# A change to a kernel

A Trainium2 kernel in raw Bass. Each change is traced through the code before it is run; then its result is given, and at the end why.

## The inputs

The reference program's inputs, by name, type and shape:

~~~text
x: float32 [12500, 64]
src: int32 [400000]
dst: int32 [400000]
edge_attr_32: float32 [400000, 32]
L0_gnn_u: float32 [16, 32]
L0_gnn_W1: float32 [192, 64]
L0_gnn_b1: float32 [64]
L0_gnn_W2: float32 [160, 64]
L0_gnn_b2: float32 [64]
L1_gnn_W1: float32 [64, 64]
L1_gnn_b1: float32 [64]
L1_gnn_We1: float32 [32, 64]
L1_gnn_be1: float32 [64]
L1_gnn_bias1: float32 [64]
L1_gnn_W2: float32 [64, 64]
L1_gnn_b2: float32 [64]
L1_gnn_We2: float32 [32, 64]
L1_gnn_be2: float32 [64]
L1_gnn_bias2: float32 [64]
L1_gnn_g1: float32 [64]
L1_gnn_beta1: float32 [64]
L1_gnn_g2: float32 [64]
L1_gnn_beta2: float32 [64]
~~~

## The kernel

This version passes the check below. Parts that the changes do not touch are left out, as marked.

~~~python
import concourse.bass as bass
from concourse import mybir
from contextlib import ExitStack
N, E, P, F, C, G = 12500, 400000, 128, 64, 32, 32
TILES = E // P
S = 5
STEPS = TILES // S
NB = -(-N // P)
NPAD = NB * P
GB = 7
NG = NB // GB
GW = GB * F
REST = N - (NB - 1) * P
STACK = 3
W0 = F + C
CAT = F + C + 2
ROWS = 125
PER = TILES // ROWS
EPS = 1e-5
HALF = P // 2
WM = 16
MW = E // WM
MOB = -(-MW // P)
MC = 5
MZERO = MOB * P - 1
WA = 64
AW = E // WA
AOB = 50
AZERO = AOB * P - 1
AOP = AOB // 2
AB = AOB + NB
AP_ = AB // 2
UNITS = (STEPS + 1) // 2
CYCLE = 16
CU = CYCLE // 2
CYCLES = STEPS // CYCLE
BUILD = AP_ // 2
HOT = 8
BATCH = 4
PAIR_BATCHES = P // BATCH
QH = NB // 2
def build(nc, a, out):
    fp32, i32, bf16 = mybir.dt.float32, mybir.dt.int32, mybir.dt.bfloat16
    ALU, ACT, AX = mybir.AluOpType, mybir.ActivationFunctionType, mybir.AxisListType
    ctx = ExitStack()
    with ctx:
        def sb(name, shape, dt=fp32):
            return ctx.enter_context(nc.sbuf_tensor(name, shape, dt))
        def sem(name):
            return ctx.enter_context(nc.semaphore(name))
        def dram(name, shape, dt=fp32):
            return nc.dram_tensor(name, shape, dt).ap()
        b_tab = dram("b_tab", (NPAD, W0))
        a_tab = dram("a_tab", (NPAD, F))
        src_rows = dram("src_rows", (AW, WA), i32)
        q_tab = dram("q_tab", (E, W0))
# ... lines 57 to 61 left out
        along = sb("along", [P, P])
# ... lines 63 to 143 left out
        stage = arena(0, (2, 2, NB, P), bf16)
# ... lines 145 to 148 left out
        hot_lo = edge_area(0, (2, HOT, P), bf16)
        hot_hi = edge_area(2 * HOT * P * 2, (2, HOT, NB), bf16)
# ... lines 151 to 157 left out
        before, shift, wrap = (over_area(n * P * 4, (P,)) for n in range(3))
# ... lines 159 to 164 left out
        at = 50176
# ... lines 166 to 175 left out
        at = 87808
# ... lines 177 to 179 left out
        a_back = arena(at + 2560, (2, F))
        a_carry_in = arena(at + 3072, (2, F))
        cat = arena(at + 3584, (2, CAT))
        cat_t = arena(at + 4368, (2 * P,), fp32, CAT)
        pair_out = arena(at + 5392, (2, F))
        square = arena(at + 5904, (2, F))
        total = arena(at + 6416, (2 * F,))
        square_total = arena(at + 6928, (2 * F,))
        rest = arena(at + 7440, (2, F))
        shift_t = arena(at + 7952, (P,), fp32, F)
        gain_t = arena(at + 8464, (1,), fp32, F)
        last_sum = arena(0, (2 * GB, F))
        last_square = [arena(n * 2 * GW * 4, (2 * GB, F)) for n in (1, 2)]
        psum = ctx.enter_context(nc.psum_tensor("psum", [P, 8, 512], fp32))
        stat_ps = psum[:, 7, :]
        along_ps = psum[:, 6, 0:P]
        ends_ps = psum[:, 6, :]
        def wide_ps(h):
            return psum[:, 2 * h:2 * h + 2, :].rearrange("p h n -> p (h n)")
        glob_ps = psum[:, 5, :]
        weights_in = sem("weights_in")
        firsts_in = sem("firsts_in")
        xt_in = [sem(f"xt_in{h}") for h in range(2)]
        tile_rows_in = [sem(f"tile_rows_in{h}") for h in range(2)]
        a_out = [sem(f"a_out{h}") for h in range(2)]
        b_out = [sem(f"b_out{h}") for h in range(2)]
        src_in = sem("src_in")
        src_turned_made = sem("src_turned_made")
        src_out = sem("src_out")
        dst_in = sem("dst_in")
        dst_padded = sem("dst_padded")
# ... lines 211 to 245 left out
        hot_made = sem("hot_made")
        built = sem("built")
        kept = sem("kept")
        adj_out = [sem(f"adj_out{h}") for h in range(2)]
# ... lines 250 to 312 left out
        class Count:
            def __init__(self, engine, own):
                self.engine, self.own, self.base, self.n = engine, own, 0, 0
            def note(self, ins):
                ins.then_inc(self.own, 1)
                self.n += 1
            def wait(self):
                self.engine.wait_ge(self.own, self.base + self.n)
            def link(self, ins):
                self.note(ins)
                self.wait()
        def wait(engine, on, value):
            if not isinstance(value, int) or value > 0:
                engine.wait_ge(on, value)
        def over(row, shape, axis):
            return row.unsqueeze(axis).to_broadcast(shape)
        def some(at, n):
            return slice(at, at + n) if isinstance(at, int) else bass.ds(at, n)
        def counted_loop(engine, count, begin, end, body):
            before_n = count.n
            body(begin)
            per = count.n - before_n
            origin = count.n
            with engine.Fori(begin + 1, end) as i:
                count.base, count.n = i * per + (origin - (begin + 1) * per), 0
                body(i)
            assert count.n == per, (count.n, per)
            count.base, count.n = 0, origin + (end - begin - 1) * per
        def first_pair(l):
            return (pair_out if l == 0 else conv[:, 0:2, :]).rearrange("p b f -> p (b f)")
        def last_pair(l):
            return (pair_out if l == 0 else conv[:, NB - 2:NB, :]).rearrange("p b f -> p (b f)")
        block = ctx.enter_context(nc.Block())
        @block.sync
        def _(sp):
# ... lines 348 to 369 left out
            for to, of in loads:
                sp.dma_start(to, of).then_inc(weights_in, 16)
            assert len(loads) == N_WEIGHTS
            def store_ab(g):
                h = g % 2
                at = slice(g * GB * P, (g + 1) * GB * P)
                sp.wait_ge(ab_kept, g + 1)
                sp.dma_start(b_tab[at, :].rearrange("(b p) f -> p b f", p=P), b_stage[:, h, :, :]).then_inc(b_out[h], 16)
                sp.dma_start(a_tab[at, :].rearrange("(b p) f -> p b f", p=P), a_stage[:, h, :, :]).then_inc(a_out[h], 16)
            def load_xt(to, g, used):
                if g >= 2:
                    sp.wait_ge(used, g - 1)
                sp.dma_start(to[0:F, g % 2, :], a["x_t"][:, g * GB * P:(g + 1) * GB * P]).then_inc(xt_in[g % 2], 16)
            for g in range(NG):
                load_xt(pre_xt, g, ab_done)
# ... lines 385 to 387 left out
            def load_unit(n0, us, one=False):
                k = slice(1, 2) if one else slice(0, 2)
                at = slice(0, 1) if one else some(n0, 2)
                sp.dma_start(index[:, us, k, :], a["src_steps"][at, :, :].rearrange("k p s -> p k s"))\
                    .then_inc(index_in[us], 16)
                sp.dma_start(eat[:, us, k, :, :], a["edge_t_steps"][at, :, :, :].rearrange("k c n e -> c k n e"))\
                    .then_inc(eat_in[us], 16)
            for u in range(3):
                load_unit(STEPS - 2 - 2 * u, u)
            sp.wait_ge(src_turned_made, 1)
            sp.dma_start(src_rows.rearrange("(q c) e -> q (c e)", q=ROWS),
                         src_turned.rearrange("p n s e -> p (n s e)")).then_inc(src_out, 16)
            sp.wait_ge(conts_kept, 1)
            sp.dma_start(m_cont[0:1], zero[0:1, 0:1]).then_inc(conts_out, 16)
            sp.dma_start(a_cont[0:1], zero[0:1, 0:1]).then_inc(conts_out, 16)
            sp.dma_start(m_cont[1:1 + NB * P].rearrange("(b p) -> b p", p=P), cont_t[:, 0, :]).then_inc(conts_out, 16)
            sp.dma_start(m_cont[1 + NB * P:1 + MOB * P].rearrange("(b p) -> b p", p=P), cont_t[:, 1, :]).then_inc(conts_out, 16)
            sp.dma_start(a_cont[1:1 + AOB * P].rearrange("(b p) -> b p", p=P), cont_t[0:AOB, 2, :]).then_inc(conts_out, 16)
            def store_pair(q, h):
                sp.wait_ge(kept, q * (2 * PAIR_BATCHES) + 2 * PAIR_BATCHES)
                for of in range(2):
                    sp.dma_start(adj[of][some(q, 1), :, :].rearrange("k p n -> (k p) n"),
                                 stage[:, h, of, :, :].rearrange("p n c -> p (n c)")).then_inc(adj_out[h], 16)
            q_windows = q_tab.rearrange("(w i) f -> w (i f)", i=WM)
            units_of = ((0, 1), (1, 2, 3), (3, 4), (4, 5, 6), (6, 7))
            def load_over(c, n):
                b = c * MC + n
                wait(sp, m_turned, b + (0 if n == 0 else -2 if n == 1 else -1))
                for uu in units_of[n]:
                    sp.wait_ge(q_out[uu % 4], (c * 2 + uu // 4) * 16 + 16)
                sp.nop(nofuse=True)
                sp.dma_start(over_win[n % 2].rearrange("p i f -> p (i f)"), q_windows[some(b * P, P), :])\
                    .then_inc(over_win_in[n], 16)
            def load_cont(b):
                wait(sp, m_scanned, b)
                sp.nop(nofuse=True)
                sp.dma_start(m_contb, m_cont[some(b * P, P)].partition_broadcast(W0)).then_inc(m_contb_in, 16)
            def store_carry(b):
                sp.wait_ge(m_back_kept, b + 1)
                sp.nop(nofuse=True)
                sp.dma_start(m_carry[some(b * P, P), :], m_back).then_inc(m_carry_out, 16)
            def over_unit(c, uu):
# ... lines 430 to 457 left out
            def tile_cycle(c, build_now, built_before):
                for uu in range(CU):
                    u, us = c * CU + uu, uu % 4
                    sp.wait_ge(added, u * 2 + 2)
                    sp.dma_start(q_tab.rearrange("(t p) f -> p t f", p=P)[:, some(u * (2 * S), 2 * S), :],
                                 rows[:, us, :, :, :].rearrange("p k s f -> p (k s) f")).then_inc(q_out[us], 16)
                    if not (isinstance(c, int) and c * CU + uu + 3 >= UNITS):
                        last_one = isinstance(c, int) and c * CU + uu + 3 == UNITS - 1
                        load_unit(c * -CYCLE + (STEPS - 2 - 2 * (uu + 3)), (uu + 3) % 4, last_one)
                    if uu == 4 and build_now:
                        store_pair(c * 2 - 2, 0)
                    if uu == 0 and built_before:
                        store_pair(c * 2 - 3, 1)
                    over_unit(c, uu)
# ... lines 472 to 494 left out
            for h in range(2):
                sp.wait_ge(a_out[h], 16 * NG // 2)
                sp.wait_ge(adj_out[h], 32 * BUILD)
            sp.dma_start(a_node[:, :, :], a_tab.rearrange("(b p) f -> p b f", p=P)).then_inc(a_node_in, 16)
            for u in range(4):
# ... lines 500 to 508 left out
                def load_contb(i, l=l):
                    if not (isinstance(i, int) and i == 0):
                        sp.wait_ge(a_scanned, i + l * AOP)
                    elif l == 0:
                        sp.wait_ge(x1_split, NG)
                    else:
                        sp.wait_ge(a_scanned, AOP)
                    sp.dma_start(a_contb[:, :], a_cont[some(i * (2 * P), 2 * P)].partition_broadcast(F))\
                        .then_inc(a_contb_in[l], 16)
                def load_adj(i, l=l):
                    for r in range(4):
                        if not (isinstance(i, int) and i == 0):
                            sp.wait_ge(adj_used[r], i + l * AP_)
                        elif l:
                            sp.wait_ge(adj_used[r], AP_)
                        sp.dma_start(ring[:, r, :, :].rearrange("p n c -> p (n c)"),
                                     adj[r // 2][some(i, 1), :, r % 2 * QH * P:(r % 2 + 1) * QH * P]
                                     .rearrange("k p n -> (k p) n")).then_inc(adj_in[r], 16)
# ... lines 527 to 545 left out
        def _(pool):
# ... lines 547 to 549 left out
            exact = dict(allow_small_or_imprecise_dtypes=True)
            nc.gpsimd.iota(along[:, :], pattern=[[1, P]], base=0, channel_multiplier=0, **exact).then_inc(consts, 1)
            nc.gpsimd.iota(node[:, :], pattern=[[P, NB]], base=0, channel_multiplier=1, **exact).then_inc(consts, 1)
            pool.wait_ge(pool_step, 6)
# ... lines 554 to 573 left out
            def gather_target(c, n):
                pool.wait_ge(over_target_made, c + 1)
                if not (isinstance(c, int) and c == 0):
                    pool.wait_ge(targeted, c * MC + (n + 1 - MC))
                pool.nop(nofuse=True)
                nc.gpsimd.indirect_dma_start(
                    a_w[:, n, :], None, a_tab[:, :],
                    bass.IndirectOffsetOnAxis(ap=over_target[:, n:n + 1], axis=0)).then_inc(a_w_in[n], 16)
            def gather_step(c, uu, k):
                us = uu % 4
                if k == 0:
                    use = c * 2 + uu // 4
                    if not (isinstance(use, int) and use == 0):
                        pool.wait_ge(q_out[us], use * 16)
                    pool.wait_ge(index_in[us], use * 16 + 16)
                    pool.nop(nofuse=True)
                for s in range(S):
                    nc.gpsimd.indirect_dma_start(
                        rows[:, us, k, S - 1 - s, :], None, b_tab[:, :],
                        bass.IndirectOffsetOnAxis(ap=index[:, us, 1 - k, s:s + 1], axis=0)).then_inc(rows_in[us][k], 16)
# ... lines 594 to 614 left out
            for h in range(2):
                pool.wait_ge(adj_out[h], 32 * BUILD)
            q_windows = q_tab.rearrange("(w i) f -> w (i f)", i=WM)
            for u in range(4):
                pool.wait_ge(q_out[u], 16 * len(range(u, UNITS, 4)))
            def gather_window(b):
                u = b % 4
                wait(pool, node_summed, b - 3 if b >= 4 else 0)
                nc.gpsimd.indirect_dma_start(
                    win[:, u, :, :].rearrange("p i f -> p (i f)"), None, q_windows,
                    bass.IndirectOffsetOnAxis(ap=m_window[:, b:b + 1], axis=0)).then_inc(win_got[u], 16)
            def gather_carry(b):
                g, q = b // GB, b % GB
                if g >= 2 and q == 0:
                    pool.wait_ge(agg_made, g - 1)
                nc.gpsimd.indirect_dma_start(
                    m_carry_in[:, g % 2, q, :], None, m_carry[:, :],
                    bass.IndirectOffsetOnAxis(ap=m_carried[:, b:b + 1], axis=0)).then_inc(m_carry_in_s[g % 2], 16)
# ... lines 633 to 639 left out
            for l in range(2):
                pool.wait_ge(a_carry_out[l], 16 * AOP)
                for i in range(NB // 2):
                    wait(pool, cat_made, i + l * (NB // 2))
                    for h in range(2):
                        b = 2 * i + h
# ... lines 646 to 654 left out
        def _(pe):
# ... lines 656 to 662 left out
            mm(stat_ps[:, 128:128 + NB], before[:, :], t[0][:, :], start=True, stop=True)
            mm(stat_ps[:, 256:256 + NB], ones[:, :], t[0][:, :], start=True, stop=True).then_inc(prefixed, 1)
            pe.wait_ge(weights_in, 16 * N_WEIGHTS)
            pe.wait_ge(globals_ready, 1)
            mm(glob_ps[:, 0:F], glob_b[:, :], w_glob[0][:, :], start=True, stop=True)
            mm(glob_ps[:, F:2 * F], glob_b[:, :], w_glob[1][:, :], start=True, stop=True).then_inc(globals_ps, 1)
            pe.wait_ge(globals_kept, 1)
            for g in range(NG):
# ... lines 671 to 688 left out
            pe.wait_ge(first_known, 1)
            mm(stat_ps[:, 0:NB], shift[:, :], first[:, 0:NB], start=True, stop=False)
            mm(stat_ps[:, 0:NB], wrap[:, :], first[:, 1:NB + 1], start=False, stop=True).then_inc(last_ps, 1)
            pe.wait_ge(ab_kept, NG)
            def before_add(c, j):
                uu, k = j // 2, j % 2
                us, half = uu % 4, k
                m = c * CYCLE + j
                use = c * 2 + uu // 4
                wait(pe, added, m - 1)
                if k == 0:
                    pe.wait_ge(eat_in[us], use * 16 + 16)
                pe.nop(nofuse=True)
                mm(psum[:, half, 2 * W0:5 * W0], eat[:, us, 1 - k, 0, :], w_edge[:, :], start=True, stop=True)
                mm(psum[:, half, 0:2 * W0], eat[0:2 * C, us, 1 - k, 1, :], w_edge[0:2 * C, W0:3 * W0], start=True, stop=True)\
                    .then_inc(pre_done, 1)
            def build_batches(c, j):
                for d in range(2):
                    n = j * 2 + d
                    s = (c - 1) * (2 * CYCLE) + n
                    pe.wait_ge(hot_made, s + 1)
                    for b in range(2):
                        r = s * 2 + b
                        bank = 2 + 2 * b
                        wait(pe, kept, r * 2 - 2)
                        pe.nop(nofuse=True)
                        for e in range(BATCH):
                            for h in range(2):
                                at = slice(h * HALF, (h + 1) * HALF)
                                one = mm(psum[:, bank + h, e * NB:(e + 1) * NB], hot_lo[at, d, b * BATCH + e, :],
                                         hot_hi[at, d, b * BATCH + e, :], start=True, stop=True)
                        one.then_inc(built, 1)
                    over_turn_at(c, j, d)
            def turn_codes():
                for n in range(2 * AP_):
                    g, q = n // 4, n % 4
                    if n % AP_ == 0:
                        pe.wait_ge(codes_made, n // AP_ + 1)
                    if q == 0 and g >= 2:
                        pe.wait_ge(codes_kept, g - 1)
                    of = (win_lo_f, win_hi_f)[n % 2][:, n // 2 * 2:n // 2 * 2 + 2, :].rearrange("p h e -> p (h e)")
                    one = nc.tensor.transpose(psum[:, 4 + g % 2, q * P:(q + 1) * P], of, ident[:, :])
                    if q == 3:
                        one.then_inc(codes_turned, 1)
                pe.wait_ge(codes_kept, AP_ // 2)
            def over_turn(b, n, part):
                if part == 0:
                    pe.wait_ge(halved, b + 1)
                    wait(pe, m_back_kept, b)
                    pe.nop(nofuse=True)
                for i in range(part * (WM // 4), (part + 1) * (WM // 4)):
                    one = mm(psum[0:W0, 7, 0:P], over_win[n % 2][:, i, :], ident[:, :], start=(i == 0), stop=(i == WM // 2 - 1))
                if part:
                    one.then_inc(m_turned, 1)
            def over_back(b):
                pe.wait_ge(m_scanned, b + 1)
                pe.nop(nofuse=True)
                nc.tensor.transpose(psum[:, 7, 256:256 + W0], m_run, ident[0:W0, 0:W0]).then_inc(m_backed, 1)
            def over_turn_at(c, j, part):
                if j in (2, 5):
                    if not (isinstance(c, int) and c == 0):
                        over_turn(c * MC - 2 + j // 5, 3 + j // 5, part)
                elif j in (8, 11, 14):
                    over_turn(c * MC + (j - 8) // 3, (j - 8) // 3, part)
            def over_back_at(c, j):
                b = c * MC
                if not (isinstance(c, int) and c == 0):
                    if j == 0:
                        over_back(b - 3)
                    elif j in (4, 7):
                        over_back(b - 2 + j // 7)
                if j in (10, 13):
                    over_back(b + (j - 10) // 3)
            def tile_cycle(c, build_now):
                for j in range(CYCLE):
                    if isinstance(c, int) and c * CYCLE + j + 2 >= STEPS:
                        pass
                    elif j + 2 < CYCLE:
                        before_add(c, j + 2)
                    else:
                        before_add(c + 1, j + 2 - CYCLE)
                    if isinstance(c, int) and c == 0 and j == 8:
                        turn_codes()
                    if build_now:
                        build_batches(c, j)
                    else:
                        over_turn_at(c, j, 0)
                        over_turn_at(c, j, 1)
                    over_back_at(c, j)
            before_add(0, 0)
            before_add(0, 1)
            tile_cycle(0, False)
            tile_cycle(1, True)
            with pe.Fori(2, BUILD + 1) as c:
                tile_cycle(c, True)
            tile_cycle(CYCLES - 1, False)
            pe.wait_ge(added, STEPS)
            pe.wait_ge(kept, 4 * PAIR_BATCHES * BUILD)
            over_back(MOB - 4)
            for b in range(MOB - 3, MOB):
                for part in range(2):
                    over_turn(b, b % MC, part)
                over_back(b)
            def node_sums(g):
                if g >= 2:
                    pe.wait_ge(agg_made, g - 1)
                for q in range(GB):
                    b = g * GB + q
                    pe.wait_ge(halved, MOB + b + 1)
                    for i in range(WM // 2):
                        one = mm(wide_ps(g % 2)[:, q * P:q * P + W0], ident[:, :], win[:, b % 4, i, :],
                                 start=(i == 0), stop=(i == WM // 2 - 1))
                    one.then_inc(node_summed, 1)
            def agg_turn(g):
                pe.wait_ge(agg_made, g + 1)
                if g >= 1:
                    pe.wait_ge(agg_t_made, g)
                for q in range(GB):
                    one = nc.tensor.transpose(wide_ps(2)[0:F, q * P:(q + 1) * P], n_sum[:, g % 2, q, 0:F], ident[:, :])
                one.then_inc(agg_turned, 1)
            def node_product(g):
                h = g % 2
                pe.wait_ge(agg_t_made, g + 1)
                if g >= 1:
                    pe.wait_ge(y_made, g)
                pe.wait_ge(xt_in[h], 16 * (NG // 2 + g // 2 + 1))
                for q in range(GB):
                    to = psum[:, 6, q * F:(q + 1) * F]
                    mm(to, agg_t[:, h, q * P:(q + 1) * P], w_2a[:, :], start=True, stop=False)
                    one = mm(to, xt[:, h, q * P:(q + 1) * P], w_2x[:, :], start=False, stop=True)
                one.then_inc(node0_out, 1)
# ... lines 820 to 823 left out
            for l in range(2):
# ... lines 825 to 841 left out
                def turn_out(i, l=l):
                    pe.wait_ge(reduced, i * 2 + 2 + l * (2 * AP_))
                    pe.nop(nofuse=True)
                    for h in range(2):
                        one = nc.tensor.transpose(psum[0:F, 2, h * P:(h + 1) * P], a_sum[:, h, :], ident[:, :])
                    one.then_inc(a_turned, 1)
                def turn_back(i, l=l):
                    pe.wait_ge(a_scanned, i + 1 + l * AOP)
                    if not (isinstance(i, int) and i == 0):
                        pe.wait_ge(a_back_kept, i + l * AOP)
                    pe.nop(nofuse=True)
                    for h in range(2):
                        one = nc.tensor.transpose(psum[:, 3, h * F:(h + 1) * F], a_run[:, h * P:(h + 1) * P],
                                                  ident[0:F, 0:F])
                    one.then_inc(a_backed, 1)
                def turn_cat(n, l=l):
                    pe.wait_ge(cat_made, n + 1 + l * (NB // 2))
                    for h in range(2):
                        one = nc.tensor.transpose(psum[0:CAT, 4, h * P:(h + 1) * P], cat[:, h, :], ident[:, :])
                    one.then_inc(cat_turned, 1)
                def product(n, l=l):
                    pe.wait_ge(cat_t_made, n + 1 + l * (NB // 2))
                    if not (isinstance(n, int) and n == 0):
                        pe.wait_ge(pair_made, n + l * (NB // 2))
                    for h in range(2):
                        one = mm(psum[:, 5, h * F:(h + 1) * F], cat_t[:, h * P:(h + 1) * P], w_cat[l][:, :],
                                 start=True, stop=True)
                    one.then_inc(node_out, 1)
                    if isinstance(n, int) and n == 0:
                        pe.wait_ge(first_kept, l + 1)
                        mm(stat_ps[:, 0:2 * F], ones[:, :], first_pair(l), start=True, stop=True).then_inc(guess_done, 1)
                def over_pair(i, l=l):
                    opens = isinstance(i, int) and i == 0
                    blocks(i, 0, False)
                    if not opens:
                        turn_out(i - 1)
                    blocks(i, 1, False)
                    if not opens:
                        turn_back(i - 1)
                def node_pair(i, l=l):
                    opens = isinstance(i, int) and i == AOP
                    blocks(i, 0, True)
                    if opens:
                        turn_out(i - 1)
                    else:
                        turn_cat(i - 1 - AOP)
                    blocks(i, 1, True)
                    if opens:
                        turn_back(i - 1)
                    else:
                        product(i - 1 - AOP)
# ... lines 893 to 904 left out
                mm(stat_ps[:, 2 * F:4 * F], ones[:, :], square_total, start=True, stop=False)
                mm(stat_ps[:, 3 * F:4 * F], unreal[:, :], square[:, 1, :], start=False, stop=True).then_inc(stat_done, 1)
                if l == 0:
                    pe.wait_ge(shift_known, 1)
                    nc.tensor.transpose(psum[0:F, 3, 0:P], gain[:, :], ident[:, :])
                    nc.tensor.transpose(psum[0:F, 3, P:2 * P], mean[:, :], ident[:, :]).then_inc(fold_turned, 1)
                    pe.wait_ge(fold_kept, 1)
                    mm(psum[:, 3, 2 * P:2 * P + F], shift_t, w_cat[1][0:F, :], start=True, stop=True).then_inc(fold_done, 1)
        @block.scalar
        def _(act):
# ... lines 915 to 930 left out
            for g in range(NG):
                h = g % 2
                of = wide_ps(h)[:, 0:GB * P].rearrange("p (q w) -> p q w", w=P)
                act.wait_ge(ab_done, g + 1)
                if g >= 2:
                    act.wait_ge(a_out[h], 16 * (g // 2))
                    act.wait_ge(b_out[h], 16 * (g // 2))
                copy(a_stage[:, h, :, :], of[:, :, 0:F])
                copy(b_stage[:, h, :, 0:F], of[:, :, F:P]).then_inc(ab_kept, 1)
            act.wait_ge(src_in, 16)
            copy(src_turned, src_nat.rearrange("p n e s -> p n s e")).then_inc(src_turned_made, 1)
            act.wait_ge(conts_turned, 1)
            copy(cont_t[:, 0:2, :].rearrange("p k e -> p (k e)"), glob_ps[0:NB, 0:2 * P])
            copy(cont_t[0:AOB, 2, :], glob_ps[0:AOB, 2 * P:3 * P]).then_inc(conts_kept, 1)
            def keep_batches(c, j):
                for d in range(2):
                    s = (c - 1) * (2 * CYCLE) + (j * 2 + d)
                    for b in range(2):
                        r = s * 2 + b
                        at = j * 4 + d * 2 + b
                        h2, column = at // PAIR_BATCHES, at % PAIR_BATCHES * BATCH
                        if column == 0 and not (isinstance(c, int) and c == 1):
                            act.wait_ge(adj_out[h2], c * 32 - 32)
                        act.wait_ge(built, r + 1)
                        for h in range(2):
                            copy(stage[:, h2, h, :, column:column + BATCH],
                                 psum[:, 2 + 2 * b + h, 0:BATCH * NB].rearrange("p (e n) -> p n e", n=NB)).then_inc(kept, 1)
            for g in range(AP_ // 2):
                act.wait_ge(codes_turned, g + 1)
                copy(codes[:, g * 4:(g + 1) * 4, :].rearrange("p k e -> p (k e)"), psum[:, 4 + g % 2, :]).then_inc(codes_kept, 1)
            def over_keep(b):
                act.wait_ge(m_backed, b + 1)
                if not (isinstance(b, int) and b == 0):
                    act.wait_ge(m_carry_out, b * 16)
                copy(m_back, psum[:, 7, 256:256 + W0]).then_inc(m_back_kept, 1)
            def over_step(c, j):
                b = c * MC
                if not (isinstance(c, int) and c == 0):
                    if j == 0:
                        over_keep(b - 3)
                    elif j in (4, 7):
                        over_keep(b - 2 + j // 7)
                if j in (10, 13):
                    over_keep(b + (j - 10) // 3)
            def keep_cycle(c, build_now=True):
                for j in range(CYCLE):
                    if build_now:
                        keep_batches(c, j)
                    over_step(c, j)
# ... lines 980 to 988 left out
            def root(g):
                act.wait_ge(var_made, g + 1)
                nc.scalar.activation(m7[:, 3, :], m7[:, 2, :], ACT.Sqrt, bias=eps[:, :], scale=1.0 / F).then_inc(dev_made, 1)
            for g in range(NG):
                act.wait_ge(agg_turned, g + 1)
                if g >= 2:
                    act.wait_ge(node0_out, g - 1)
                copy(agg_t[:, g % 2, :], wide_ps(2)[0:F, 0:GB * P]).then_inc(agg_t_made, 1)
                root(g)
            for l in range(2):
                def keep_carry(i, l=l):
                    act.wait_ge(a_backed, i + 1 + l * AOP)
                    if not (isinstance(i, int) and i == 0):
                        act.wait_ge(a_carry_out[l], i * 16)
                    copy(a_back[:, :, :].rearrange("p b f -> p (b f)"), psum[:, 3, 0:2 * F]).then_inc(a_back_kept, 1)
                    act.wait_ge(a_back_kept, i + 1 + l * AOP)
                    act.dma_start(a_carry[l][some(i * (2 * P), 2 * P), :].rearrange("(b p) f -> p b f", p=P), a_back[:, :, :])\
                        .then_inc(a_carry_out[l], 16)
                def keep_cat(n, l=l):
                    act.wait_ge(cat_turned, n + 1 + l * (NB // 2))
                    if not (isinstance(n, int) and n == 0):
                        act.wait_ge(node_out, n + l * (NB // 2))
                    copy(cat_t[:, :], psum[0:CAT, 4, 0:2 * P]).then_inc(cat_t_made, 1)
                keep_carry(0)
                with act.Fori(1, AOP) as i:
# ... lines 1014 to 1019 left out
            def last_root(i):
                pair = slice(i * 2 * GB, (i + 1) * 2 * GB)
                act.wait_ge(last_var_made, i + 1)
                nc.scalar.activation(t[3][:, pair], t[2][:, pair], ACT.Sqrt, bias=eps[:, :], scale=1.0 / F)\
                    .then_inc(last_dev_made, 1)
            def last_scale(i):
                act.wait_ge(last_recip_made, i + 1)
                for b in range(i * 2 * GB, (i + 1) * 2 * GB):
                    one = nc.scalar.activation(conv[:, b, :], conv[:, b, :], ACT.Copy, scale=t[4][:, b:b + 1])
                one.then_inc(final_made, 1)
            for i in range(NG // 2):
                pair = slice(i * 2 * GB, (i + 1) * 2 * GB)
                act.wait_ge(last_centred, i + 1)
                wait(act, last_var_made, i - 1)
                nc.scalar.activation(last_square[i % 2], conv[:, pair, :], ACT.Square).then_inc(last_squared, 1)
                if i == NG // 2 - 1:
# ... lines 1036 to 1041 left out
        def _(dve):
            V = nc.vector
# ... lines 1044 to 1046 left out
            def prefix():
                link(V.tensor_copy(t[1][:, :], stat_ps[:, 256:256 + NB]))
                link(V.tensor_tensor_scan(t[2][:, :], ones[:, 0:NB], t[1][:, :], 0.0, ALU.mult, ALU.add))
                link(V.tensor_tensor(t[3][:, :], t[2][:, :], t[1][:, :], ALU.subtract))
                link(V.tensor_tensor(t[3][:, :], t[3][:, :], stat_ps[:, 128:128 + NB], ALU.add))
# ... lines 1052 to 1059 left out
            dve.wait_ge(consts, N_CONSTS)
            count.wait()
            for n in range(STACK):
                one = V.tensor_copy(w_edge[n * C:(n + 1) * C, (2 - n) * W0 + F:(3 - n) * W0],
# ... lines 1064 to 1073 left out
            for of, n, w in ((m_dst, MW // P, WM), (a_dst, AW // P, WA)):
                link(V.tensor_scalar(of[:, n:, :].rearrange("p b i -> p (b i)"), along[:, 0:(of.shape[1] - n) * w], 0.0, -1.0, ALU.mult, ALU.add))
                note(V.tensor_scalar(of[:, n:, w - 1], along[:, 0:of.shape[1] - n], 0.0, -2.0, ALU.mult, ALU.add))
            count.wait()
            V.memset(m_ends[:, 0, MOB:MOB + 1], -1.0).then_inc(dst_padded, 1)
            V.memset(m_ends[:, 1, MOB:MOB + 1], -2.0)
# ... lines 1080 to 1096 left out
            for of, ends, n, w in ((m_dst, m_ends, MOB, WM), (a_dst, a_ends, AOB, WA)):
                note(V.tensor_copy(ends[:, 0, 0:n], of[:, :, 0]))
                note(V.tensor_copy(ends[:, 1, 0:n], of[:, :, w - 1]))
            count.wait()
            V.tensor_scalar(m_target[:, :], m_ends[:, 1, 0:MOB], 0.0, None, ALU.max).then_inc(ends_known, 1)
            note(V.tensor_tensor(m_mask[:, 0:MOB, :], m_dst, over(m_ends[:, 1, 0:MOB], [P, MOB, WM], 2), ALU.is_equal))
# ... lines 1103 to 1107 left out
            V.tensor_tensor(a_cont_p, ends_ps[:, 2 * MOB + AOB:2 * (MOB + AOB)], a_ends[:, 1, 0:AOB], ALU.is_equal)\
                .then_inc(conts_known, 1)
            count.wait()
            note(V.tensor_tensor(m_mask[:, 0:MOB, :], m_mask[:, 0:MOB, :], over(m_cond, [P, MOB, WM], 2), ALU.mult))
            note(V.tensor_tensor(a_mask[:, 0:AOB, :], a_mask[:, 0:AOB, :], over(a_cond, [P, AOB, WA], 2), ALU.mult))
            def compare(i):
                for h in range(2):
                    g = i * 2 + h
                    wait(dve, rows_compared, g)
                    dve.wait_ge(tile_rows_in[h], i * (16 * GB) + 16 * GB)
                    link(V.tensor_tensor(is_less, tile_rows[:, h, :, :],
                                         over(node[:, some(g * GB, GB)], [P, GB, P], 2), ALU.is_lt))
                    V.tensor_reduce(t[5][:, some(g * GB, GB)], is_less, AX.X, ALU.add).then_inc(rows_compared, 1)
# ... lines 1121 to 1128 left out
            def windows(w, shift_by, index_to, z, mask, at, part):
                link(V.tensor_scalar(index_to, whole[0][:, :], shift_by, None, ALU.arith_shift_right))
                link(V.tensor_copy(t[0][:, :], index_to))
                note(V.scalar_tensor_tensor(t[1][:, :], t[0][:, :], -float(w), first[:, 0:NB], ALU.mult, ALU.add))
                note(V.scalar_tensor_tensor(t[2][:, :], t[0][:, :], -float(w), last[:, :], ALU.mult, ALU.add))
                link(V.tensor_scalar(t[4][:, :], t[0][:, :], -1.0 - z, None, ALU.add))
                link(V.tensor_scalar(t[5][:, :], t[1][:, :], 0.0, None, ALU.is_lt))
                link(V.tensor_tensor(t[5][:, :], t[5][:, :], t[4][:, :], ALU.mult))
                note(V.tensor_scalar((m_carried if w == WM else a_carried)[:, :], t[5][:, :], float(z), None, ALU.add))
                wide = [P, NB, w]
                low = below[:, :, 0:w]
                slots = over(along[:, 0:w], wide, 1)
                note(V.tensor_tensor(mask[:, at:at + NB, :], slots, over(t[1][:, :], wide, 2), ALU.is_ge))
                link(V.tensor_tensor(low, slots, over(t[2][:, :], wide, 2), ALU.is_lt))
                V.tensor_tensor(mask[:, at:at + NB, :], mask[:, at:at + NB, :], low, ALU.mult).then_inc(masks_made, 1)
            def sources(index_in_i, index_f, to, n):
                link(V.tensor_scalar(whole[1][:, 0:n], index_in_i, 1, None, ALU.bitwise_and))
                link(V.scalar_tensor_tensor(t[5][:, 0:n], whole[1][:, 0:n], 2.0, index_f, ALU.mult, ALU.subtract))
                link(V.tensor_scalar(to, t[5][:, 0:n], float(AW - 2), 0.0, ALU.add, ALU.max))
            link(V.tensor_copy(win_i, node[:, 0:AOB]))
            sources(win_i, node[:, 0:AOB], a_source[:, 0:AOB], AOB)
            windows(WA, 6, tile_of[:, :], AZERO, a_mask, AOB, 0)
            sources(tile_of[:, :], t[0][:, :], a_source[:, AOB:AB], NB)
            dve.wait_ge(masks_made, 1)
            note(V.memset(m7[:, :, :], 0.0))
            count.wait()
            V.memset(mean[:, :], 0.0).then_inc(windows_known, 1)
            windows(WM, 4, m_window[:, :], MZERO, m_mask, MOB, 0)
            dve.wait_ge(masks_made, 2)
            count.wait()
            link(V.tensor_copy(along_ps, along[:, :]))
            def add_step(c, j):
                uu, k = j // 2, j % 2
                us = uu % 4
                m = c * CYCLE + j
                dve.wait_ge(pre_done, m + 1)
                dve.wait_ge(rows_in[us][k], (c * 2 + uu // 4) * (16 * S) + 16 * S)
                of = rows[:, us, k, :, :].rearrange("p s f -> p (s f)")
                V.tensor_tensor(of, psum[:, k, 0:S * W0], of, ALU.add).then_inc(added, 1)
            def make_hot(c, j, d):
                s = (c - 1) * (2 * CYCLE) + (j * 2 + d)
                wait(dve, built, s * 2 - 2)
                h2 = j // (CYCLE // 2)
                j0 = (j % (CYCLE // 2) * 2 + d) * HOT
                for to, lanes, n, of in ((hot_lo, along_ps, P, 0), (hot_hi, psum[:, 6, 1:NB + 1], NB, 1)):
                    code = codes[:, some(c * 4 + (h2 * 2 + of - 4), 1), j0:j0 + HOT].rearrange("p o e -> p (o e)")
                    one = V.tensor_tensor(to[:, d, :, :], over(lanes, [P, HOT, n], 1), over(code, [P, HOT, n], 2), ALU.is_equal)
                one.then_inc(hot_made, 1)
            def window_terms(k, it, mask, target):
                of, ea = it[:, :, 0:F], it[:, :, F:W0]
                V.tensor_tensor(of, of, over(target, [P, WM, F], 1), ALU.add).then_inc(targeted, 1)
                V.tensor_tensor(ea, ea, over(mask, [P, WM, C], 2), ALU.mult).then_inc(masked, 1)
                dve.wait_ge(targeted, k + 1)
                V.scalar_tensor_tensor(of, of, 0.0, over(mask, [P, WM, F], 2), ALU.max, ALU.mult).then_inc(relued, 1)
                dve.wait_ge(masked, k + 1)
                dve.wait_ge(relued, k + 1)
                n = WM // 2
                V.tensor_tensor(it[:, 0:n, :], it[:, 0:n, :], it[:, n:2 * n, :], ALU.add).then_inc(halved, 1)
            def over_target_of(c, n):
                if not (isinstance(c, int) and c == 0):
                    dve.wait_ge(a_w_in[MC - 1], c * 16)
                V.tensor_copy(over_target[:, 0:n], m_target[:, some(c * MC, n)]).then_inc(over_target_made, 1)
            def over_terms(c, n):
                b = c * MC + n
                dve.wait_ge(over_win_in[n], c * 16 + 16)
                dve.wait_ge(a_w_in[n], c * 16 + 16)
                window_terms(b, over_win[n % 2], m_mask[:, some(b, 1), :].rearrange("p o i -> p (o i)"), a_w[:, n, :])
            def over_scan(b):
                dve.wait_ge(m_turned, b + 1)
                dve.wait_ge(m_contb_in, b * 16 + 16)
                if not (isinstance(b, int) and b == 0):
                    dve.wait_ge(m_backed, b)
                    V.tensor_copy(carry[:, :], m_run[:, P - 1:P]).then_inc(carried_on, 1)
                    dve.wait_ge(carried_on, b)
                V.tensor_tensor_scan(m_run, m_contb, psum[0:W0, 7, 0:P], carry[:, 0:1], ALU.mult, ALU.add)\
                    .then_inc(m_scanned, 1)
# ... lines 1205 to 1219 left out
            def tile_cycle(c, build_now):
                for j in range(CYCLE):
                    if build_now:
                        make_hot(c, j, 0)
                    add_step(c, j)
                    if build_now:
                        make_hot(c, j, 1)
                    if isinstance(c, int) and c == 0 and j == 7:
                        dve.wait_ge(source_in, 16 * AB)
                        for n in range(2):
                            at = slice(n * AP_, (n + 1) * AP_)
                            note(V.tensor_scalar(win_hi[:, at, :], win_lo[:, at, :], 7, None, ALU.arith_shift_right))
                            link(V.tensor_scalar(win_lo[:, at, :], win_lo[:, at, :], P - 1, None, ALU.bitwise_and))
                            note(V.tensor_copy(win_lo_f[:, at, :], win_lo[:, at, :]))
                            count.wait()
                            V.scalar_tensor_tensor(win_hi_f[:, at, :], win_hi[:, at, :], 1.0, a_mask[:, at, :], ALU.add, ALU.mult)\
                                .then_inc(codes_made, 1)
                    over_step(c, j)
# ... lines 1238 to 1251 left out
            for h in range(2):
                dve.wait_ge(adj_out[h], 32 * BUILD)
            note(V.memset(xt[F:F + 1, :, :], 1.0))
            V.memset(edge_cat[:, :, C + 1:C + 2], 1.0)
            V.tensor_copy(edge_cat[:, :, C:C + 1], degree[:, :].unsqueeze(2))
            dve.wait_ge(a_node_in, 16)
            dve.wait_ge(xn_in, 16)
            def split(of, to):
                b0, b1, b2 = (to[:, :, n * F:(n + 1) * F] for n in range(3))
                return b0, b1, b2
            def node_terms(g):
                for q in range(GB):
                    b = g * GB + q
                    dve.wait_ge(win_got[b % 4], 16 * (b // 4 + 1))
                    window_terms(MOB + b, win[:, b % 4, :, :], m_mask[:, MOB + b, :], a_node[:, b, :])
            def node_sums(g):
                h = g % 2
                if g >= 2:
                    dve.wait_ge(agg_turned, g - 1)
                dve.wait_ge(m_carry_in_s[h], 16 * GB * (g // 2 + 1))
                dve.wait_ge(node_summed, (g + 1) * GB)
                blocks = slice(g * GB, (g + 1) * GB)
                sums = wide_ps(h)[:, 0:GB * P].rearrange("p (q w) -> p q w", w=P)
                note(V.tensor_tensor(edge_cat[:, blocks, 0:C], sums[:, :, F:W0], m_carry_in[:, h, :, F:W0], ALU.add))
                count.wait()
                V.tensor_tensor(n_sum[:, h, :, 0:F], sums[:, :, 0:F], m_carry_in[:, h, :, 0:F], ALU.add)\
                    .then_inc(agg_made, 1)
# ... lines 1279 to 1308 left out
            for l in range(2):
                def reduce_block(i, h, l=l):
                    dve.wait_ge(adj_used[2 * h + 1], i + 1 + l * AP_)
                    V.tensor_reduce(a_sum[:, h, :], psum[:, h, 0:3 * F].rearrange("p (k f) -> p f k", f=F), AX.X, ALU.add)\
                        .then_inc(reduced, 1)
# ... lines 1314 to 1329 left out
                def inputs_of(n, l=l):
# ... lines 1331 to 1340 left out
                    dve.wait_ge(reduced, i * 2 + 2 + l * (2 * AP_))
                    count.wait()
                    V.tensor_tensor(cat[:, :, 0:F], a_sum[:, :, :], a_carry_in[:, :, :], ALU.add).then_inc(cat_made, 1)
                def outputs_of(n, l=l):
# ... lines 1345 to 1377 left out
                def node_pair(n):
                    inputs_of(n)
                    if not (isinstance(n, int) and n == 0):
                        outputs_of(n - 1)
# ... lines 1382 to 1397 left out
                if l == 0:
# ... lines 1399 to 1401 left out
                    dve.wait_ge(fold_done, 1)
                    count.wait()
                    link(V.tensor_scalar(w_cat[1][0:F, :], w_cat[1][0:F, :], gain_t, None, ALU.mult))
                    V.tensor_tensor(w_cat[1][W0:CAT, :], w_cat[1][W0:CAT, :], psum[W0:CAT, 3, 2 * P:2 * P + F], ALU.add)\
                        .then_inc(folded, 1)
            def last_var(i):
                dve.wait_ge(last_squared, i + 1)
                V.tensor_reduce(t[2][:, i * 2 * GB:(i + 1) * 2 * GB], last_square[i % 2], AX.X, ALU.add)\
                    .then_inc(last_var_made, 1)
            def last_recip(i):
                pair = slice(i * 2 * GB, (i + 1) * 2 * GB)
                dve.wait_ge(last_dev_made, i + 1)
                V.reciprocal(t[4][:, pair], t[3][:, pair]).then_inc(last_recip_made, 1)
# ... lines 1415 to 1437 left out
N_CONSTS = 7
N_WEIGHTS = 28
def kernel(**inputs):
# ... lines 1441 to 1452 left out
    tiles = ea.reshape(TILES, P, C)[::-1].reshape(STEPS, S, P, C)
# ... lines 1454 to 1458 left out
    handles = {n: nc.dram_tensor(f"in_{n}", v.shape, mybir.dt.from_np(v.dtype), kind="ExternalInput").ap()
               for n, v in arrays.items()}
    out = nc.dram_tensor("out", (N, F), mybir.dt.float32, kind="ExternalOutput").ap()
# ... lines 1462 to 1465 left out
~~~

## The check

Each version is built for the chip and then run in the instruction-level simulator with its race detector on. The run must end, and the outputs must be finite and agree with the reference within bounds. A version can fail by a data race, a semaphore race, a deadlock, NaN or inf, wrong values, a read of memory that it has not written, or a refusal by the build. The simulator fills memory that was never written with NaN and refuses most reads of bytes that still belong to an earlier tile. The race detector takes semaphore waits and drains, with what follows from them, as order. Queue order serves between TensorE's matmuls and transposes, except in the row-tile case below; on another engine it does not order a compute instruction's write after an earlier compute instruction's read, whatever the distance. It also counts as data races, when nothing orders them, two engines on one PSUM bank and 32-partition quadrant, reads included; two matmuls from different row tiles of one tiling mode into one bank and quadrant; and two Pool instructions in which different Q7 cores both read or both write the same 16 partitions, the cores being counted from each operand's start partition. A wait on an engine's compute instruction covers its earlier compute instructions. Most reads of SBUF or PSUM bytes last written under another tensor's name are refused, padding included.

## Change 1, to the kernel above

~~~diff
--- before.py
+++ after.py
@@ -38,6 +38,8 @@
 HOT = 8
 BATCH = 4
 PAIR_BATCHES = P // BATCH
+BANKS = 5
+CYCLE_UNITS = 4 * PAIR_BATCHES
 QH = NB // 2
 def build(nc, a, out):
     fp32, i32, bf16 = mybir.dt.float32, mybir.dt.int32, mybir.dt.bfloat16
@@ -192,7 +194,6 @@
         last_square = [arena(n * 2 * GW * 4, (2 * GB, F)) for n in (1, 2)]
         psum = ctx.enter_context(nc.psum_tensor("psum", [P, 8, 512], fp32))
         stat_ps = psum[:, 7, :]
-        along_ps = psum[:, 6, 0:P]
         ends_ps = psum[:, 6, :]
         def wide_ps(h):
             return psum[:, 2 * h:2 * h + 2, :].rearrange("p h n -> p (h n)")
@@ -704,20 +705,21 @@
                     .then_inc(pre_done, 1)
             def build_batches(c, j):
                 for d in range(2):
-                    n = j * 2 + d
-                    s = (c - 1) * (2 * CYCLE) + n
-                    pe.wait_ge(hot_made, s + 1)
+                    pe.wait_ge(hot_made, (c - 1) * (2 * CYCLE) + (j * 2 + d) + 1)
                     for b in range(2):
-                        r = s * 2 + b
-                        bank = 2 + 2 * b
-                        wait(pe, kept, r * 2 - 2)
-                        pe.nop(nofuse=True)
-                        for e in range(BATCH):
-                            for h in range(2):
-                                at = slice(h * HALF, (h + 1) * HALF)
-                                one = mm(psum[:, bank + h, e * NB:(e + 1) * NB], hot_lo[at, d, b * BATCH + e, :],
+                        for h in range(2):
+                            n = j * 8 + d * 4 + b * 2 + h
+                            r = (c - 1) * CYCLE_UNITS + n
+                            if n >= BANKS:
+                                pe.wait_ge(kept, r - BANKS + 1)
+                            elif n < CYCLE_UNITS % BANKS and not (isinstance(c, int) and c == 1):
+                                pe.wait_ge(kept, r - CYCLE_UNITS % BANKS + 1)
+                            pe.nop(nofuse=True)
+                            at = slice(h * HALF, (h + 1) * HALF)
+                            for e in range(BATCH):
+                                one = mm(psum[:, 2 + n % BANKS, e * NB:(e + 1) * NB], hot_lo[at, d, b * BATCH + e, :],
                                          hot_hi[at, d, b * BATCH + e, :], start=True, stop=True)
-                        one.then_inc(built, 1)
+                            one.then_inc(built, 1)
                     over_turn_at(c, j, d)
             def turn_codes():
                 for n in range(2 * AP_):
@@ -943,18 +945,14 @@
             copy(cont_t[:, 0:2, :].rearrange("p k e -> p (k e)"), glob_ps[0:NB, 0:2 * P])
             copy(cont_t[0:AOB, 2, :], glob_ps[0:AOB, 2 * P:3 * P]).then_inc(conts_kept, 1)
             def keep_batches(c, j):
-                for d in range(2):
-                    s = (c - 1) * (2 * CYCLE) + (j * 2 + d)
-                    for b in range(2):
-                        r = s * 2 + b
-                        at = j * 4 + d * 2 + b
-                        h2, column = at // PAIR_BATCHES, at % PAIR_BATCHES * BATCH
-                        if column == 0 and not (isinstance(c, int) and c == 1):
-                            act.wait_ge(adj_out[h2], c * 32 - 32)
-                        act.wait_ge(built, r + 1)
-                        for h in range(2):
-                            copy(stage[:, h2, h, :, column:column + BATCH],
-                                 psum[:, 2 + 2 * b + h, 0:BATCH * NB].rearrange("p (e n) -> p n e", n=NB)).then_inc(kept, 1)
+                for n in range(j * 8, j * 8 + 8):
+                    at, h = n // 2, n % 2
+                    h2, column = at // PAIR_BATCHES, at % PAIR_BATCHES * BATCH
+                    if column == 0 and h == 0 and not (isinstance(c, int) and c == 1):
+                        act.wait_ge(adj_out[h2], c * 32 - 32)
+                    act.wait_ge(built, (c - 1) * CYCLE_UNITS + n + 1)
+                    copy(stage[:, h2, h, :, column:column + BATCH],
+                         psum[:, 2 + n % BANKS, 0:BATCH * NB].rearrange("p (e n) -> p n e", n=NB)).then_inc(kept, 1)
             for g in range(AP_ // 2):
                 act.wait_ge(codes_turned, g + 1)
                 copy(codes[:, g * 4:(g + 1) * 4, :].rearrange("p k e -> p (k e)"), psum[:, 4 + g % 2, :]).then_inc(codes_kept, 1)
@@ -1156,7 +1154,6 @@
             windows(WM, 4, m_window[:, :], MZERO, m_mask, MOB, 0)
             dve.wait_ge(masks_made, 2)
             count.wait()
-            link(V.tensor_copy(along_ps, along[:, :]))
             def add_step(c, j):
                 uu, k = j // 2, j % 2
                 us = uu % 4
@@ -1167,10 +1164,10 @@
                 V.tensor_tensor(of, psum[:, k, 0:S * W0], of, ALU.add).then_inc(added, 1)
             def make_hot(c, j, d):
                 s = (c - 1) * (2 * CYCLE) + (j * 2 + d)
-                wait(dve, built, s * 2 - 2)
+                wait(dve, built, s * 4 - 4)
                 h2 = j // (CYCLE // 2)
                 j0 = (j % (CYCLE // 2) * 2 + d) * HOT
-                for to, lanes, n, of in ((hot_lo, along_ps, P, 0), (hot_hi, psum[:, 6, 1:NB + 1], NB, 1)):
+                for to, lanes, n, of in ((hot_lo, along[:, :], P, 0), (hot_hi, along[:, 1:NB + 1], NB, 1)):
                     code = codes[:, some(c * 4 + (h2 * 2 + of - 4), 1), j0:j0 + HOT].rearrange("p o e -> p (o e)")
                     one = V.tensor_tensor(to[:, d, :, :], over(lanes, [P, HOT, n], 1), over(code, [P, HOT, n], 2), ALU.is_equal)
                 one.then_inc(hot_made, 1)
~~~

### Trace

1. The diff, hunk by hunk.
- Constants: `BANKS = 5`, `CYCLE_UNITS = 4 * PAIR_BATCHES` = 128; `CYCLE_UNITS % BANKS` = 3.
- `along_ps` (bank 6, columns 0:128) is removed.
- `build_batches`: a unit is now one (b, h), four matmuls into bank `2 + n % 5` (banks 2 to 6); `built` rises once per unit; new waits on `kept`.
- `keep_batches`: one copy per unit n from the same bank; `built` awaited per unit; the `adj_out` wait needs `h == 0`.
- `link(V.tensor_copy(along_ps, ...))` is removed.
- `make_hot`: waits for `built` at `s * 4 - 4`; lanes come from SBUF `along`.

2. Counts. Each cycle has 16 steps of 8 units, 128 in all, matching `CYCLE_UNITS`. `kept` rose by two per (d, b) before, also 128 a cycle. `store_pair` waits `q * 64 + 64`; q = 0 needs units n = 0..63, which are `at` 0..31, `h2` = 0. BUILD = 74 // 2 = 37, and the final `kept >= 128 * 37` = 4736 holds. `built` grows from 2368 to 4736, the size `kept` already reaches. One engine raises each semaphore. In the printed lines only ScalarE and `make_hot` wait on `built`.

3. Bank reuse inside a cycle. Does a matmul overwrite a bank before its copy is done? Unit n >= 5 waits `kept >= r - 4`, which means units 0..r-5 are copied; r-5 is the last user of that bank. For c = 1, n = 5: `kept >= 1`, bank 2, unit 0. For n = 127: `kept >= 123`, bank 4, unit 122. Each copy carries its own `.then_inc(kept, 1)`, so the count stands for finished copies.

4. Bank reuse across cycles. n = 125, 126, 127 use banks 2, 3, 4; n = 123, 124 use banks 5, 6. At c = 2, n = 0 (r = 128, bank 2) waits `kept >= 126`, covering unit 125. n = 1 waits 127, n = 2 waits 128. n = 3 and 4 have no wait of their own, but follow the wait for 128 in the same stream, which covers units 123 and 124. At c = 37, n = 0: r = 4608, wait 4606, the same pattern. In the loop c is a register, and the values stay positive.

5. Row tiles. h = 0 uses partitions 0..63 and h = 1 partitions 64..127, so they are different row tiles. The Trainium skill, "PSUM — Partial Sum Buffer", says different row tiles must not use one bank at the same time and that software has to order them. Earlier each bank had a fixed h; now with 5 banks, n and n+5 differ in parity, so a bank alternates row tiles. Is that ordered? Unit r-5 raises `built` on its last matmul, ScalarE waits `built >= r - 4`, copies, raises `kept`, and TensorE waits for it before unit r. This chain of semaphores orders the two writes. Across cycles, 125 (h = 1) to 0 (h = 0) is covered by the waits of step 4. All four matmuls of a unit share one h.

6. First units, c = 1, n = 0..4, no `kept` wait. Banks 2 to 5 were opened the same way before, but the order must still be shown. Banks 4 and 5: `turn_codes` ends with `pe.wait_ge(codes_kept, AP_ // 2)` at c = 0, j = 8, which covers ScalarE's reads of the codes and its earlier `glob_ps` copies. Banks 2 and 3: `pe.wait_ge(ab_kept, NG)` covers ScalarE's reads of `wide_ps(1)`. Any VectorE read of `wide_ps` before the build precedes the first `hot_made` increment, which TensorE awaits.

7. Bank 6, new as a target of the build's matmuls. Earlier users are TensorE's writes of `ends_ps` and VectorE's read in `V.tensor_tensor(a_cont_p, ends_ps[...], ...)`. That read comes before `make_hot(1, 0, 0)` in the VectorE stream, and `pe.wait_ge(hot_made, 1)` covers earlier VectorE instructions. The same wait orders the earlier TensorE writes, since VectorE had to wait for them before reading. With the lanes moved to SBUF, no printed VectorE line reads bank 6 during the build; VectorE touches banks 0, 1 (`add_step`) and 7 (`over_scan`). VectorE's `over_step` and the other uses of `ends_ps` are left out. `along_ps` appears in the printed lines only at the three places the diff edits. After the build, `node_product` writes bank 6 behind `pe.wait_ge(kept, 4 * PAIR_BATCHES * BUILD)`. All build matmuls have `start=True`, so old bits do not matter; 4 × 98 = 392 columns fit one bank, and the copy reads exactly those.

8. Reuse of `hot_lo[:, d]` and `hot_hi[:, d]`. `make_hot` for s overwrites slot d, last read by step s-2, units 4(s-2)..4(s-2)+3. All are done when `built >= 4s - 4`. For s = 0 and 1 the values are -4 and 0, which `wait` skips; nothing read those slots earlier in the build. s = 2 waits 4, covering units 0..3. s = 32 (c = 2, j = 0) waits 124. The increment sits on each unit's last matmul, and the Trainium skill, "TensorE: Matmul & The Clock Gate", states that matmuls finish in program order.

9. New operand `along`. GpSimd writes it with `iota(along[:, :], ...).then_inc(consts, 1)`, and VectorE waits `consts >= N_CONSTS`. It is its own `sb` tensor of [128, 128] fp32; `along[:, 1:99]` lies inside. No printed line rewrites it, and the values equal those the removed copy held. Both inputs, `along` and `codes`, are now in SBUF and start at partition 0, so the rule on differing start quadrants is not touched. Two SBUF inputs contend with GpSimd reads for a port, which costs time only. The same broadcast form is used in `windows` with `over(along[:, 0:w], wide, 1)`.

10. The removed `link`. It took a note and a wait on VectorE's own semaphore. Just before it stand `dve.wait_ge(masks_made, 2)` and `count.wait()`, which already cover the last mask write and the noted instructions. `Count` tallies its own n, so later waits shift by themselves. Other waits on that semaphore are not in the printed lines.

11. `stage` reuse. `column == 0` holds for n = 0, 1, 64, 65; the wait now runs at n = 0 and 64. `adj_out[h2] >= c * 32 - 32` covers both stores (`of` = 0, 1, 16 each), so n = 1 and 65 are covered by the wait just before. The mapping `at = n // 2`, `h = n % 2` matches TensorE's (d, b, h).

12. Deadlock. TensorE at unit r needs copy r-5 (or r-3); that needs `built` from units already issued. Previously it needed `kept >= 2r' - 2`, so the new waits reach no further ahead. `make_hot` needs the same steps as before. ScalarE's `over_keep` stays after step j's copies, and TensorE's `over_back_at(c, j)` follows step j's units, which need only copies issued before that `over_keep`. At the cycle boundary n = 2 needs unit 127 of the previous cycle, with no blocked wait ahead of it.

13. Weighing. No fault was followed to a failure. The riskiest new access is the alternation of row tiles on one bank, closed by `pe.wait_ge(kept, r - BANKS + 1)` and its boundary form; next is the first write of bank 6, closed by the `hot_made` wait. The remaining risk lies in left-out lines touching bank 6. The forecast is a pass.

Verdict before the run: it passes the check (chance of passing: 88 in 100).

### Result

The version passed the check. It also gave the right result on a Trainium2 chip.

## Why change 1 passed

A near version failed with a data race:

~~~text
PsumBankConflict: PSUM bank conflict (core 0): PE WRITE(psum) and the earlier PE WRITE(psum) both use PSUM bank 2, partitions 0-31, and nothing orders them: the earlier instruction is PE instruction #353 and engine PE is only synchronized with PE instructions through #348. PSUM collision: two Tensor Engine matmuls from different row tiles (stationary operands at SBUF partitions 0 and 64, tiling mode 64x128) write the same PSUM bank quadrant (partitions 0-127 and 0-127) without ordering. The PE array runs different row tiles of one tiling mode concurrently; on trn2 this is NRT error 1004 (PSUM_COLLISION) at 4 or more fp32 columns per matmul and silently wrong sums at 1-2 columns.
[cut]
~~~

From that version to this one (the hunks that bear on the fault; 4 others are left out):

~~~diff
--- before.py
+++ after.py
@@ -707,19 +707,18 @@
                 for d in range(2):
                     pe.wait_ge(hot_made, (c - 1) * (2 * CYCLE) + (j * 2 + d) + 1)
-                    for b in range(4):
-                        n = j * 8 + d * 4 + b
-                        r = (c - 1) * CYCLE_BATCHES + n
-                        if n >= BANKS:
-                            pe.wait_ge(kept, r - BANKS + 1)
-                        elif n < CYCLE_BATCHES % BANKS and not (isinstance(c, int) and c == 1):
-                            pe.wait_ge(kept, r - CYCLE_BATCHES % BANKS + 1)
-                        pe.nop(nofuse=True)
-                        for e in range(BATCH):
-                            for h in range(2):
-                                at = slice(h * HALF, (h + 1) * HALF)
-                                to = (h * BATCH + e) * NB
-                                one = mm(psum[:, 2 + n % BANKS, to:to + NB], hot_lo[at, d, b * BATCH + e, :],
+                    for b in range(2):
+                        for h in range(2):
+                            n = j * 8 + d * 4 + b * 2 + h
+                            r = (c - 1) * CYCLE_UNITS + n
+                            if n >= BANKS:
+                                pe.wait_ge(kept, r - BANKS + 1)
+                            elif n < CYCLE_UNITS % BANKS and not (isinstance(c, int) and c == 1):
+                                pe.wait_ge(kept, r - CYCLE_UNITS % BANKS + 1)
+                            pe.nop(nofuse=True)
+                            at = slice(h * HALF, (h + 1) * HALF)
+                            for e in range(BATCH):
+                                one = mm(psum[:, 2 + n % BANKS, e * NB:(e + 1) * NB], hot_lo[at, d, b * BATCH + e, :],
                                          hot_hi[at, d, b * BATCH + e, :], start=True, stop=True)
-                        one.then_inc(built, 1)
+                            one.then_inc(built, 1)
                     over_turn_at(c, j, d)
             def turn_codes():
~~~

The rule comes from the Trainium skill, "PSUM — Partial Sum Buffer": matmuls from different row tiles must not write one bank and quadrant at the same time, and software has to order them. The message states the same rule.

The near version ran `for h in range(2)` inside one unit. It sent both halves to `psum[:, 2 + n % BANKS, to:to + NB]` with no wait between them. `h = 0` has its stationary operand at partition 0 and `h = 1` at partition 64, the two starts that the message names. Disjoint columns from `to = (h * BATCH + e) * NB` do not help, since the conflict is per bank and quadrant. The pair is likely two neighbouring matmuls of one unit on bank 2. At 98 columns each, the message puts this at error 1004 on trn2 (not run).

This version fixes `at` once per unit, so the four matmuls that write one bank (392 of its 512 columns) are of one row tile. The kernel before the change interleaved `h` too, but wrote `bank + h`.

The remaining exposure is that units n and n + 5 share a bank with opposite `h`. `pe.wait_ge(kept, r - BANKS + 1)` closes it: ScalarE's copy of unit r - 5 waited for `built`. At a cycle boundary, the waits for 126, 127 and 128 (c = 2) do the same.

The trace in hindsight. Step 5 decided it: the row tiles that alternate on one bank are ordered through `built` and `kept`.

Step 12 is false in "the new waits reach no further ahead". At c = 2, n = 1 now waits for `kept >= 127`, where the old batch holding that unit waited for 126. No harm follows, since the copy of unit 126 needs only `built >= 127`.

Steps 6, 7 and 9 rested on left-out lines: any VectorE read of `wide_ps` before the build, TensorE's writes of `ends_ps`, and any other write of `along`. The pass settles these doubts, and that of left-out lines touching bank 6, for the checker.

To carry over. When a change reassigns PSUM banks to matmuls whose stationary operands start at different partitions, list which row tile writes each bank in turn. Two row tiles of one tiling mode on one bank and quadrant need a semaphore chain or an explicit drain between them, even at disjoint columns.
